# A change to a kernel

A Trainium2 kernel in raw Bass. Each change is traced through the code before it is run; then its result is given, and at the end why.

## The inputs

From the reference program:

~~~python
kernel_name = 'mk_seq_postln_d1_jaxref_r8_59decb'
_drawn_inputs = setup_inputs
def setup_inputs(seed: int=0):
    np.random.seed(seed)
    _w = jnp.asarray
    def _L0_attn_setup():
        import jax, jax.numpy as jnp
        import numpy as np
        B, T, D = (2, 256, 512)
        H, KVH = (32, 8)
        HD = D // H
        key = jax.random.key(seed)
        ks = jax.random.split(key, 5)
        s = 0.02
        return {'x': jax.random.normal(ks[0], (B, T, D), dtype=jnp.float32), 'Wq': jax.random.normal(ks[1], (D, D), dtype=jnp.float32) * s, 'bq': jnp.zeros((D,), dtype=jnp.float32), 'Wk': jax.random.normal(ks[2], (D, KVH * HD), dtype=jnp.float32) * s, 'bk': jnp.zeros((KVH * HD,), dtype=jnp.float32), 'Wv': jax.random.normal(ks[3], (D, KVH * HD), dtype=jnp.float32) * s, 'bv': jnp.zeros((KVH * HD,), dtype=jnp.float32), 'Wo': jax.random.normal(ks[4], (D, D), dtype=jnp.float32) * s, 'bo': jnp.zeros((D,), dtype=jnp.float32)}
    _L0_attn_in = _L0_attn_setup()
    def _L0_ffn_setup():
        import jax, jax.numpy as jnp
        import numpy as np
        HIDDEN = 512
        INTER = 1376
        def _ternary_quantize(w):
            scale = jnp.mean(jnp.abs(w))
            return jnp.clip(jnp.round(w / scale), -1.0, 1.0) * scale
        key = jax.random.key(seed)
        kx, kg, ku, kd = jax.random.split(key, 4)
        x = jax.random.normal(kx, (2, 256, HIDDEN), dtype=jnp.float32)
        w_gate = _ternary_quantize(jax.random.normal(kg, (INTER, HIDDEN), dtype=jnp.float32) * 0.02)
        w_up = _ternary_quantize(jax.random.normal(ku, (INTER, HIDDEN), dtype=jnp.float32) * 0.02)
        w_down = _ternary_quantize(jax.random.normal(kd, (HIDDEN, INTER), dtype=jnp.float32) * 0.02)
        return {'x': x, 'w_gate': w_gate, 'w_up': w_up, 'w_down': w_down}
    _L0_ffn_in = _L0_ffn_setup()
    _d = {'L0_attn_x': _L0_attn_in['x'], 'L0_attn_Wq': _L0_attn_in['Wq'], 'L0_attn_bq': _L0_attn_in['bq'], 'L0_attn_Wk': _L0_attn_in['Wk'], 'L0_attn_bk': _L0_attn_in['bk'], 'L0_attn_Wv': _L0_attn_in['Wv'], 'L0_attn_bv': _L0_attn_in['bv'], 'L0_attn_Wo': _L0_attn_in['Wo'], 'L0_attn_bo': _L0_attn_in['bo'], 'L0_ffn_w_gate': _L0_ffn_in['w_gate'], 'L0_ffn_w_up': _L0_ffn_in['w_up'], 'L0_ffn_w_down': _L0_ffn_in['w_down']}
    _x0 = _d['L0_attn_x']
    _d['L0_attn_x'] = jax.random.normal(jax.random.fold_in(jax.random.key(seed), 1), (4, 256, 512), dtype=_x0.dtype)
    del _x0
    return _d
def setup_inputs(seed=0):
    import zlib
    import numpy as np
    out = dict(_drawn_inputs(seed))
    spreads = {'L0_attn_bq': (0.0, 0.8),
     'L0_attn_bk': (0.0, 0.8),
     'L0_attn_bv': (0.0, 0.1),
     'L0_attn_bo': (0.0, 0.1)}
    factors = {'L0_attn_Wq': 8.0, 'L0_attn_Wk': 8.0}
    for name, (base, spread) in spreads.items():
        noise = np.random.default_rng([zlib.crc32(name.encode()), seed]).standard_normal(out[name].shape)
        drawn = base * np.exp(spread * noise) if base else spread * noise
        out[name] = jnp.asarray(drawn.astype(out[name].dtype))
    for name, factor in factors.items():
        out[name] = (out[name] * factor).astype(out[name].dtype)
    return out
~~~

## The kernel

This version passes the check below. Parts that the changes do not touch are left out, as marked.

~~~python
from contextlib import ExitStack
import concourse.bass as bass
from concourse import mybir
ALU = mybir.AluOpType
ACT = mybir.ActivationFunctionType
AX = mybir.AxisListType
F32 = mybir.dt.float32
F32R = mybir.dt.float32r
BF16 = mybir.dt.bfloat16
I16 = mybir.dt.int16
I32 = mybir.dt.int32
P = 128
WARM_UP = 7
BANK = 512
LN_EPS = 1e-5
MASKED = -1e30
ROUND_TO_INT = 1.5 * 2.0 ** 23
TRUNC_OFFSET = 0.5 - 2.0 ** -13
ABS_12_BITS = 0x7FFFF000
def layer(nc, xT, x_tok, w_qkv, b_qkv, w_o, b_o, w_gate_up, w_down, out):
    D, N = xT.shape
    T = 256
    HD = 16
    H = D // HD
    KV = (w_qkv.shape[1] - D) // 2 // HD
    REP = H // KV
    NB = N // T
    TT = N // P
    C = D // P
    I_TILES = w_down.shape[0]
    HALF = N // 2
    TTH = TT // 2
    STEPS = NB * KV
    UNIT = 4
    UH = UNIT * REP
    KVD = KV * HD
    QKV = D + 2 * KVD
    W4 = 4 * HD
    EXTRA = 3 * HD
    LAG2, LAGV, LAGT = 6, 7, 8
    SCALE = float(HD) ** -0.5
    assert REP == 4 and C == 4 and T == 2 * P and QKV == 768
    ctx = ExitStack()
    with ctx:
        def keep(name, shape, dt):
            return ctx.enter_context(nc.sbuf_tensor(name, shape, dt))
        def sem(name):
            return ctx.enter_context(nc.semaphore(name))
        bank = [ctx.enter_context(nc.psum_tensor(f"bank{i}", [P, BANK], F32)) for i in range(8)]
        identity = keep("identity", [P, P], F32)
        identity_bf = keep("identity_bf", [P, P], BF16)
        later_keys = keep("later_keys", [P, REP, P], BF16)
        early_queries = keep("early_queries", [P, REP, P], BF16)
        bo_rows = keep("bo_rows", [P, D], F32)
        stats = keep("stats", [P, 2, 6], F32)
        mean_var = keep("mean_var", [P, TT, 2], F32)
        std = keep("std", [P, TT], F32)
        rstd = keep("rstd", [P, TT], F32)
        eps_col = keep("eps_col", [P, 1], F32)
        def in_turn(stack):
            return lambda name, shape, dt: stack.enter_context(nc.sbuf_tensor(name, shape, dt))
        with ExitStack() as first:
            sb = in_turn(first)
            o_tok = sb("o_tok", [P, TT, D], F32)
            with ExitStack() as attention:
                sb = in_turn(attention)
                wh = sb("wqkv_hi", [P, C, QKV], F32R)
                wl = sb("wqkv_lo", [P, C, QKV], F32R)
                xh = sb("xT_hi", [P, C, HALF], F32R)
                xl = sb("xT_lo", [P, C, HALF], F32R)
                qkv_rows = sb("qkv_rows", [P, 2, QKV], F32)
                q_stack = sb("q_stack", [P, 2, H, W4], F32)
                k_stack = sb("k_stack", [P, 2, KV, W4], F32)
                bqkv_rows = sb("bqkv_rows", [P, QKV], F32)
                QT = sb("QT", [P, H // 2, HALF], F32R)
                KT = sb("KT", [P, 2, KV, HALF], F32R)
                v_ones = sb("v_ones", [P, TT, KV, 2 * HD], F32)
                probs = sb("probs", [P, 2, 3, REP, P], F32)
                neg_max = sb("neg_max", [P, 2, 2, UH], F32)
                max_rows = sb("max_rows", [UH, 2, 2, T], F32R)
                o_cols = sb("o_cols", [P, 2, T], F32)
# ... lines 82 to 89 left out
        with ExitStack() as ffn:
# ... lines 91 to 95 left out
            ol = sb("oT_lo", [P, 2, C, P], F32R)
            gu_raw = sb("gate_up_raw", [P, 2, 2, C, P], F32)
            wd_raw = sb("w_down_raw", [P, 2, D], F32)
            y = sb("y", [P, 2, D], F32)
            x1h = sb("x1T_hi", [P, C, N], F32R)
            x1l = sb("x1T_lo", [P, C, N], F32R)
            inter_q = sb("inter_q", [P, I_TILES, N], F32R)
            silu_g = sb("silu_g", [P, 2, BANK], F32)
            val = sb("val", [P, 2, BANK], F32)
            mag = sb("mag", [P, 2, BANK], F32)
            floor_mag = sb("floor_mag", [P, 2, BANK], I16)
            sign = sb("sign", [P, 2, BANK], BF16)
            q_int = sb("q_int", [P, 2, BANK], BF16)
            guh = sb("gate_up_hi", [P, 2, 2, C, P], F32R)
            gul = sb("gate_up_lo", [P, 2, 2, C, P], F32R)
        w_in = [sem(f"w_in{c}") for c in range(C)]
        x_in = [sem(f"x_in{c}") for c in range(C)]
        xb_in = sem("xb_in")
        x2_in, bias_in, max_in, wo_in, x1_in = sem("x2_in"), sem("bias_in"), sem("max_in"), sem("wo_in"), sem("x1_in")
        raw_in = [sem("raw_in0"), sem("raw_in1")]
        stored = [sem("stored0"), sem("stored1")]
        consts, zeroed = sem("consts"), sem("zeroed")
        w_hi, w_lo, x_hi, x_lo, x2_lo = sem("w_hi"), sem("w_lo"), sem("x_hi"), sem("x_lo"), sem("x2_lo")
        q_done, kv_done = sem("q_done"), sem("kv_done")
        q_biased, kv_biased = sem("q_biased"), sem("kv_biased")
        q_hi, k_hi, q_lo, k_lo, v_in = sem("q_hi"), sem("k_hi"), sem("q_lo"), sem("k_lo"), sem("v_in")
        stack_t = sem("stack_t")
        t_act, t_dve = sem("t_act"), sem("t_dve")
        s0_done, s1_done, max0, max1 = sem("s0_done"), sem("s1_done"), sem("max0"), sem("max1")
        max_t, max_hi, max_lo = sem("max_t"), sem("max_hi"), sem("max_lo")
        st_done, exp_done, pv_done = sem("st_done"), sem("exp_done"), sem("pv_done")
        o_out, o_t, sum_inv, o_norm = sem("o_out"), sem("o_t"), sem("sum_inv"), sem("o_norm")
        wo_hi, wo_lo, x_bo = sem("wo_hi_s"), sem("wo_lo_s"), sem("x_bo")
        ot_done, ot_hi, ot_lo, wo_done = sem("ot_done"), sem("ot_hi"), sem("ot_lo"), sem("wo_done")
        y_done, var_done, std_done, x1_done = sem("y_done"), sem("var_done"), sem("std_done"), sem("x1_done")
        x1_t, x1_hi, x1_lo = sem("x1_t"), sem("x1_hi"), sem("x1_lo")
        gu_hi, gu_lo, wd_hi, wd_lo = sem("gu_hi"), sem("gu_lo"), sem("wd_hi"), sem("wd_lo")
        gate_done, up_done, silu_done, val_done = sem("gate_done"), sem("up_done"), sem("silu_done"), sem("val_done")
        sign_done, inter_done = sem("sign_done"), sem("inter_done")
        down_done, dmag_done, dsign_done = sem("down_done"), sem("dmag_done"), sem("dsign_done")
        var2_done, std2_done, out_done = sem("var2_done"), sem("std2_done"), sem("out_done")
        dve_step = sem("dve_step")
        TR = H // 2 // 4 + 1
        def copied_by(tt):
            if tt in (2, 3):
                return (0, 1, 2, 3, TR - 1), (TR - 1,)
            return ((1, 3, TR - 1), (0, 2, TR - 1)) if tt >= TTH else ((0, 2, TR - 1), (1, 3, TR - 1))
        def copies(engine, tt, j=TR - 1):
            return sum(len(copied_by(t)[engine]) for t in range(tt)) + copied_by(tt)[engine].index(j) + 1
        qkv_behind = {2: 4, 4: 5}
        stacks_behind = {0: 2, 1: 3}
        for b in range(2, NB):
            for k in range(2):
                if b > 2:
                    qkv_behind[KV * b - 7 + k] = 2 * b + k
                stacks_behind[KV * b - 3 + k] = 2 * b + k
        assert LAG2 <= KV - 2
        WO_AT = range(26, 26 + C)
        GU_AT = range(30, 32)
        project_behind = {STEPS + 1 + k: k for k in range(TT - 2)}
        def at(s):
            return s // KV, s % KV, s // KV % (NB // 2)
        def qkv_banks(tt):
            return {1: (3, 4), 2: (5, 6), 3: (3, 4), 4: (3, 4), 5: (5, 6)}.get(tt, (0, 1))
        def ring(tt):
            return (5, 6, 7) if tt in (1, 2, 3) else (1, 2, 0)
        def ot_bank(tt):
            return 7 if tt == TT - 1 else 0
        def down_part(n):
            if n < TT - 1:
                return n, 0, slice(0, D), bank[4 + n % 4][:, :]
            half = n - (TT - 1)
            return TT - 1, half, slice(half * D // 2, (half + 1) * D // 2), bank[(7, 3)[half]][:, 0:D // 2]
        PAIRED = (I_TILES - 1) // 2
        def out_of_bank(copy, tt, j, done, half):
            tok = slice(tt % TTH * P, tt % TTH * P + P)
            src = bank[ring(tt)[j % 3]][:, :].rearrange("p (k q) -> p k q", k=4)
            if j < TR - 1:
                copy(QT[:, 4 * j:4 * j + 4, tok], src).then_inc(done, 1)
            else:
                keys = slice(W4 * half, W4 * half + W4)
                copy(KT[0:W4, 0, half:KV:2, tok], src[keys])
                copy(KT[W4:P, 1, half:KV:2, tok], src[keys]).then_inc(done, 1)
        block = ctx.enter_context(nc.Block())
        @block.sync
        def _(sp):
            for c in range(C):
                sp.dma_start(w_raw[:, c, :], w_qkv[c * P:(c + 1) * P, :]).then_inc(w_in[c], 16)
                sp.dma_start(x_raw[:, c, 0:T], xT[c * P:(c + 1) * P, 0:T]).then_inc(x_in[c], 16)
            sp.dma_start(x_raw[:, :, T:HALF], xT[:, T:HALF].rearrange("(c p) n -> p c n", p=P)).then_inc(xb_in, 16)
            sp.dma_start(bqkv_rows[:, :], b_qkv.partition_broadcast(P)).then_inc(bias_in, 16)
            sp.dma_start(bo_rows[:, :], b_o.partition_broadcast(P)).then_inc(bias_in, 16)
            sp.wait_ge(x_lo, C + 1)
            sp.wait_ge(x_hi, C + 1)
            sp.dma_start(x_raw[:, :, :], xT[:, HALF:N].rearrange("(c p) n -> p c n", p=P)).then_inc(x2_in, 16)
            def maxima(u):
                b, g0 = u * UNIT // KV, u * UNIT % KV
                cols = slice(b % 2 * T, b % 2 * T + T)
                sp.wait_ge(max_lo, u + 1)
                sp.wait_ge(max_hi, u + 1)
                for j in range(2):
                    for r in range(2):
                        row = W4 * j + EXTRA + r
                        sp.dma_start(QT[row:row + 1, 2 * g0:2 * g0 + UH // 2, cols].bitcast(F32),
                                     max_rows[j:UH:2, u % 2, r, :].bitcast(F32)).then_inc(max_in, 16)
            for u in range(STEPS // UNIT - 2):
                maxima(u)
            sp.wait_ge(stack_t, TR * TT)
            sp.dma_start(wo_raw[:, :, :], w_o.rearrange("(c p) n -> p c n", p=P)).then_inc(wo_in, 16)
            sp.dma_start(x1[:, :, :], x_tok.rearrange("(t p) d -> p t d", p=P)).then_inc(x1_in, 16)
            def weights(t, slot):
                sp.dma_start(gu_raw[:, slot], w_gate_up[t]).then_inc(raw_in[slot], 16)
                sp.dma_start(wd_raw[:, slot], w_down[t]).then_inc(raw_in[slot], 16)
            weights(0, 0)
            weights(1, 1)
            for u in range(STEPS // UNIT - 2, STEPS // UNIT):
                maxima(u)
            with sp.Fori(1, PAIRED) as i:
                for k in range(2):
                    for split in (gu_hi, gu_lo, wd_hi, wd_lo):
                        sp.wait_ge(split, 2 * i + (k - 1))
                    weights(2 * i + k, k)
            for split in (gu_hi, gu_lo, wd_hi, wd_lo):
                sp.wait_ge(split, I_TILES - 2)
            weights(I_TILES - 1, 0)
            for tt in range(TT):
                sp.wait_ge(out_done, tt + 1)
                sp.dma_start(out[tt * P:(tt + 1) * P, :], y[:, tt % 2, :]).then_inc(stored[tt % 2], 16)
            for k in range(2):
                sp.wait_ge(stored[k], 16 * TT // 2)
        @block.gpsimd
        def _(pool):
            nc.gpsimd.memset(identity[:, :], 0.0).then_inc(zeroed, 1)
            nc.gpsimd.memset(identity_bf[:, :], 0.0).then_inc(zeroed, 1)
            nc.gpsimd.memset(later_keys[:, :, :], 0.0).then_inc(zeroed, 1)
            nc.gpsimd.memset(early_queries[:, :, :], 0.0).then_inc(zeroed, 1)
            pool.wait_ge(zeroed, 4)
            for m in (identity, identity_bf):
                nc.gpsimd.affine_select(out=m[:, :], in_=m[:, :], compare_op=ALU.not_equal, fill=1.0, base=0,
                                        pattern=[[-1, P]], channel_multiplier=1).then_inc(consts, 1)
            for m, sign_of_key in ((later_keys, -1), (early_queries, 1)):
                nc.gpsimd.affine_select(out=m[:, :, :], in_=m[:, :, :], compare_op=ALU.is_ge, fill=MASKED, base=0,
                                        pattern=[[0, REP], [sign_of_key, P]],
                                        channel_multiplier=-sign_of_key).then_inc(consts, 1)
            nc.gpsimd.memset(q_stack[:, :, :, EXTRA:W4], 0.0).then_inc(consts, 1)
            nc.gpsimd.memset(k_stack[:, :, :, EXTRA:EXTRA + 2], 1.0).then_inc(consts, 1)
            nc.gpsimd.memset(k_stack[:, :, :, EXTRA + 2:W4], 0.0).then_inc(consts, 1)
            nc.gpsimd.memset(eps_col[:, :], LN_EPS).then_inc(consts, 1)
            nc.gpsimd.memset(v_ones[:, :, :, HD:2 * HD], 1.0).then_inc(consts, 1)
            pool.wait_ge(consts, 9)
            nc.gpsimd.memset(KT[W4:P, 0, :, :].bitcast(F32), 0.0).then_inc(consts, 1)
            pool.wait_ge(consts, 10)
            nc.gpsimd.memset(KT[0:W4, 1, :, :].bitcast(F32), 0.0).then_inc(consts, 1)
            pool.wait_ge(consts, 11)
            def stack_lo(tt):
                par = tt % 2
                pool.wait_ge(q_hi, tt + 1)
                q = qkv_rows[:, par, 0:D].rearrange("p (h d) -> p h d", d=HD)
                nc.gpsimd.tensor_tensor(q_stack[:, par, :, 2 * HD:EXTRA].bitcast(F32R), q,
                                        q_stack[:, par, :, 0:HD], ALU.subtract).then_inc(q_lo, 1)
                pool.wait_ge(k_hi, tt + 1)
                k = qkv_rows[:, par, D:D + KVD].rearrange("p (h d) -> p h d", d=HD)
                nc.gpsimd.tensor_tensor(k_stack[:, par, :, HD:2 * HD].bitcast(F32R), k,
                                        k_stack[:, par, :, 0:HD], ALU.subtract).then_inc(k_lo, 1)
            for tt in range(TT):
                stack_lo(tt)
                if tt == TTH - 1:
                    for c in range(C):
                        pool.wait_ge(x_hi, C + 1 + c + 1)
                        nc.gpsimd.tensor_tensor(xl[:, c, :], x_raw[:, c, :], xh[:, c, :].bitcast(F32),
                                                ALU.subtract).then_inc(x2_lo, 1)
            for c in range(C):
                pool.wait_ge(wo_hi, c + 1)
                nc.gpsimd.tensor_tensor(wol[:, c, :], wo_raw[:, c, :], woh[:, c, :].bitcast(F32),
                                        ALU.subtract).then_inc(wo_lo, 1)
            pool.wait_ge(x1_in, 16)
            pool.wait_ge(bias_in, 32)
            for tt in range(TT):
                nc.gpsimd.tensor_tensor(x1[:, tt, :], x1[:, tt, :], bo_rows[:, :], ALU.add).then_inc(x_bo, 1)
            def gate_up_lo(t, slot):
                pool.wait_ge(gu_hi, t + 1)
                nc.gpsimd.tensor_tensor(gul[:, slot], gu_raw[:, slot], guh[:, slot].bitcast(F32),
                                        ALU.subtract).then_inc(gu_lo, 1)
            def down_lo(t, slot):
                pool.wait_ge(wd_hi, t + 1)
                nc.gpsimd.tensor_tensor(wdl[:, t, :], wd_raw[:, slot, :], wdh[:, t, :].bitcast(F32),
                                        ALU.subtract).then_inc(wd_lo, 1)
            for split_lo in (gate_up_lo, down_lo):
                for t in range(2):
                    split_lo(t, t)
            with pool.Fori(1, PAIRED) as i:
                for k in range(2):
                    gate_up_lo(2 * i + k, k)
                    down_lo(2 * i + k, k)
            gate_up_lo(I_TILES - 1, 0)
            down_lo(I_TILES - 1, 0)
        @block.tensor
        def _(pe):
            def mm(out, lhsT, rhs, start, stop, shared=False):
                return nc.tensor.matmul(out, lhsT, rhs, start=start, stop=stop, skip_group_check=shared)
            def wait_copied(tt, j=TR - 1):
                if j in copied_by(tt)[0]:
                    pe.wait_ge(t_act, copies(0, tt, j))
                if j in copied_by(tt)[1]:
                    pe.wait_ge(t_dve, copies(1, tt, j))
            def qkv(*tiles):
                parts = ((slice(0, D), q_done), (slice(D, QKV), kv_done))
                for c in range(C):
                    if 0 in tiles:
                        pe.wait_ge(w_hi, c + 1)
                        pe.wait_ge(w_lo, c + 1)
                        pe.wait_ge(x_hi, c + 1)
                        pe.wait_ge(x_lo, c + 1)
                    if 2 in tiles and c == 0:
                        pe.wait_ge(x_hi, C + 1)
                        pe.wait_ge(x_lo, C + 1)
                    if TTH in tiles:
                        pe.wait_ge(x_hi, C + 1 + c + 1)
                        pe.wait_ge(x2_lo, c + 1)
                    for tt in tiles:
                        tok = slice(tt % TTH * P, tt % TTH * P + P)
                        for part, (cols, done) in enumerate(parts):
                            o = bank[qkv_banks(tt)[part]][:, 0:cols.stop - cols.start]
                            mm(o, xh[:, c, tok], wh[:, c, cols], c == 0, False)
                            mm(o, xh[:, c, tok], wl[:, c, cols], False, False)
                            last = mm(o, xl[:, c, tok], wh[:, c, cols], False, c == C - 1)
                            if c == C - 1:
                                last.then_inc(done, 1)
            def transpose_stacks(tt):
                par = tt % 2
                for j in range(TR):
# ... lines 327 to 332 left out
                    for k in range(4):
                        if j < TR - 1:
                            src = q_stack[:, par, 2 * (4 * j + k):2 * (4 * j + k) + 2, :].rearrange("p h r -> p (h r)")
                        else:
                            src = k_stack[:, par, 2 * k:2 * k + 2, :].rearrange("p h r -> p (h r)")
                        last = nc.tensor.transpose(bank[ring(tt)[j % 3]][:, k * P:(k + 1) * P], src, identity[:, :])
                    last.then_inc(stack_t, 1)
            def scores0(s):
# ... lines 341 to 350 left out
                keys = slice(bh * T, bh * T + P)
                mm(bank[0][:, :], identity_bf[:, :], later_keys[:, :, :].rearrange("p h k -> p (h k)"), True, False, True)
                for c in range(2):
                    last = mm(bank[0][:, c * T:(c + 1) * T], QT[:, 2 * g + c, keys], KT[:, :, g, keys], False, c == 1, True)
                last.then_inc(s0_done, 1)
            def scores1(s):
# ... lines 357 to 362 left out
                for c in range(2):
                    if s:
                        pe.wait_ge(max1, 2 * s - 1 + c)
                    mm(bank[1 + c][:, :], QT[:, 2 * g + c, bh * T + P:bh * T + T], KT[:, :, g, bh * T:bh * T + T],
                       True, False, True)
                    mm(bank[1 + c][:, :].rearrange("p (h k) -> p h k", h=2)[:, :, P:T], identity_bf[:, :],
                       later_keys[:, 0:2, :], False, True, True).then_inc(s1_done, 1)
            def transpose_maxima(u):
                pe.wait_ge(max1, 2 * UNIT * (u + 1))
                pe.wait_ge(max0, UNIT * (u + 1))
                if o_transposed[0]:
                    pe.wait_ge(o_norm, o_transposed[0])
                elif u == 0:
                    wait_copied(TTH - 1)
                for qt in range(2):
                    last = nc.tensor.transpose(bank[7][0:UH, qt * P:(qt + 1) * P], neg_max[:, u % 2, qt, :], identity[:, :])
                last.then_inc(max_t, 1)
            def scores_t(s):
# ... lines 381 to 383 left out
                for a in range(2):
                    if s:
                        pe.wait_ge(exp_done, 3 * (s - 1) + a + 1)
                    elif a == 0:
                        pe.wait_ge(kv_biased, 6)
                    mm(bank[3 + a][:, :], KT[:, a, g, bh * T:bh * T + P], q, True, False, True)
                    mm(bank[3 + a][:, :].rearrange("p (h c q) -> p h c q", h=2, c=2)[:, :, 0, :], identity_bf[:, :],
                       early_queries[:, 0:2, :], False, True, True).then_inc(st_done, 1)
                if s:
                    pe.wait_ge(exp_done, 3 * s)
                mm(bank[5][:, :], identity_bf[:, :], early_queries[:, :, :].rearrange("p h q -> p (h q)"), True, False, True)
                for a in range(2):
                    last = mm(bank[5][:, a * T:(a + 1) * T], KT[:, a, g, bh * T + P:bh * T + T], q[:, :, P:T], False, a == 1, True)
                last.then_inc(st_done, 1)
            def pv(s):
                b, g, bh = at(s)
                pe.wait_ge(exp_done, 3 * (s + 1))
                if s:
                    pe.wait_ge(o_out, s)
                for j in range(REP):
                    mm(bank[6][32 * j:32 * j + 32, 0:T], v_ones[:, 2 * b, g, :], probs[:, s % 2, 0:3:2, j, :], True, False, True)
                for j in range(REP):
                    last = mm(bank[6][32 * j:32 * j + 32, P:T], v_ones[:, 2 * b + 1, g, :], probs[:, s % 2, 1, j, :],
                              False, True, True)
                last.then_inc(pv_done, 1)
            o_transposed, max_transposed = [0], [0]
            def transpose_o(s):
                pe.wait_ge(o_out, s + 1)
                pe.wait_ge(max_lo, max_transposed[0])
                if s:
                    pe.wait_ge(o_norm, s)
                for qt in range(2):
                    last = nc.tensor.transpose(bank[7][:, qt * P:(qt + 1) * P], o_cols[:, s % 2, qt * P:(qt + 1) * P],
                                               identity[:, :])
                last.then_inc(o_t, 1)
                o_transposed[0] = s + 1
            def transpose_ot(tt):
                if tt == TT - 1:
                    pe.wait_ge(ot_lo, tt - 1)
                elif tt:
                    pe.wait_ge(ot_lo, tt)
                else:
                    pe.wait_ge(max0, STEPS)
                    pe.wait_ge(max1, 2 * STEPS)
# ... lines 428 to 434 left out
            def project(tt):
                pe.wait_ge(ot_hi, tt + 1)
                pe.wait_ge(ot_lo, tt + 1)
                if tt >= 2:
                    pe.wait_ge(y_done, tt - 1)
                o = bank[1 + tt % 2][:, :]
                for c in range(C):
                    mm(o, oh[:, tt % 2, c, :], woh[:, c, :], c == 0, False)
                    mm(o, oh[:, tt % 2, c, :], wol[:, c, :], False, False)
                    last = mm(o, ol[:, tt % 2, c, :], woh[:, c, :], False, c == C - 1)
                last.then_inc(wo_done, 1)
            def transpose_x1(tt):
                pe.wait_ge(x1_done, tt + 1)
                if tt == 0:
                    pe.wait_ge(exp_done, 3 * STEPS)
                    pe.wait_ge(o_out, STEPS)
                if tt >= 4:
                    pe.wait_ge(x1_lo, tt - 3)
                for c in range(C):
                    last = nc.tensor.transpose(bank[3 + tt % 4][:, c * P:(c + 1) * P], x1[:, tt, c * P:(c + 1) * P],
                                               identity[:, :])
                last.then_inc(x1_t, 1)
            pe.wait_ge(consts, 4)
            for _ in range(WARM_UP):
                mm(bank[7][:, :], identity_bf[:, :], later_keys[:, :, :].rearrange("p h k -> p (h k)"), True, True)
            qkv(0, 1)
            qkv(2)
            pe.wait_ge(consts, 11)
            pe.wait_ge(q_biased, 1)
            pe.wait_ge(kv_biased, 1)
            transpose_stacks(0)
            pe.wait_ge(q_biased, 3)
            pe.wait_ge(kv_biased, 3)
            transpose_stacks(1)
            qkv(3)
            for i in range(STEPS + LAGT):
                behind = max(qkv_behind.get(i - 1, 0), stacks_behind.get(i - 1, 0)) >= TTH and i > LAG2
                if i < STEPS:
                    scores0(i)
                    if behind:
                        scores_t(i - LAG2)
                    scores1(i)
                if i and i % UNIT == 0 and i < STEPS:
                    transpose_maxima(i // UNIT - 1)
                    max_transposed[0] = i // UNIT
                if LAG2 <= i < STEPS + LAG2 and not behind:
# ... lines 481 to 494 left out
                if i in qkv_behind:
# ... lines 496 to 498 left out
                    elif qkv_behind[i] == 4:
                        pe.wait_ge(kv_biased, 4)
                    else:
                        wait_copied(3)
                    qkv(qkv_behind[i])
                if i in stacks_behind:
                    tt = stacks_behind[i]
                    if tt >= TTH:
                        pe.wait_ge(max0, i + 1)
                        pe.wait_ge(max1, 2 * (i + 1))
                    else:
                        wait_copied(tt - 1)
                    transpose_stacks(tt)
# ... lines 512 to 520 left out
            def gate_up(k, unit, between=None):
                slot, tok = k // 2, slice(k % 2 * HALF, k % 2 * HALF + HALF)
                for m, (free, done) in enumerate(((silu_done, gate_done), (val_done, up_done))):
# ... lines 524 to 526 left out
                    for c in range(C):
                        mm(o, guh[:, slot, m, c, :], x1h[:, c, tok], c == 0, False)
                        mm(o, guh[:, slot, m, c, :], x1l[:, c, tok], False, False)
                        last = mm(o, gul[:, slot, m, c, :], x1h[:, c, tok], False, c == C - 1)
                        if between and (m, c) == (1, 1):
                            between()
                    last.then_inc(done, 1)
            def transpose_second_half():
                for tt in range(TTH, TT):
                    transpose_x1(tt)
            for k in range(4):
# ... lines 538 to 545 left out
                if k % 2 == 0:
                    pe.wait_ge(gu_hi, k // 2 + 1)
                    pe.wait_ge(gu_lo, k // 2 + 1)
                gate_up(k, None, transpose_second_half if k == 0 else None)
            with pe.Fori(1, PAIRED) as i:
                for k in range(4):
# ... lines 552 to 562 left out
            for n in range(TT + 1):
# ... lines 564 to 567 left out
                for t in range(I_TILES):
                    if n % TTH == 0 and t >= I_TILES - 2:
                        pe.wait_ge(inter_done, min(2 * t + 1 + n // TTH, 2 * I_TILES))
                    mm(o, inter_q[:, t, tok], wdh[:, t, cols], t == 0, False)
                    last = mm(o, inter_q[:, t, tok], wdl[:, t, cols], False, t == I_TILES - 1)
                last.then_inc(down_done, 1)
        @block.scalar
        def _(act):
            def split_x(chunks, tok):
                nc.scalar.copy(xh[:, chunks, tok], x_raw[:, chunks, tok]).then_inc(x_hi, 1)
# ... lines 578 to 584 left out
            def stack_hi(tt):
# ... lines 586 to 588 left out
                else:
                    act.wait_ge(consts, 11)
                act.wait_ge(q_biased, tt + 1)
                q = qkv_rows[:, par, 0:D].rearrange("p (h d) -> p h d", d=HD)
# ... lines 593 to 598 left out
            def copy_stacks(tt):
                for j in copied_by(tt)[0]:
                    act.wait_ge(stack_t, TR * tt + j + 1)
                    out_of_bank(nc.scalar.copy, tt, j, t_act, 0)
            def o_hi(tt):
                act.wait_ge(ot_done, tt + 1)
                if tt >= 2:
                    act.wait_ge(wo_done, tt - 1)
                nc.scalar.copy(oh[:, tt % 2].rearrange("p c q -> p (c q)"), bank[ot_bank(tt)][:, :]).then_inc(ot_hi, 1)
# ... lines 608 to 620 left out
            def copy_o(e):
                act.wait_ge(pv_done, e + 1)
                if e >= 2:
                    act.wait_ge(o_t, e - 1)
                nc.scalar.copy(o_cols[:, e % 2, :], bank[6][:, 0:T]).then_inc(o_out, 1)
            def split_gate_up(slot, free=None):
                if free is not None:
                    act.wait_ge(up_done, free)
                nc.scalar.copy(guh[:, slot], gu_raw[:, slot]).then_inc(gu_hi, 1)
            def deviation(first, last, var, done):
                act.wait_ge(var, last)
                nc.scalar.activation(std[:, first:last], mean_var[:, first:last, 1], ACT.Sqrt,
                                     bias=eps_col[:, 0:1]).then_inc(done, 1)
# ... lines 634 to 664 left out
            def x1_high(tt):
                act.wait_ge(x1_t, tt + 1)
                nc.scalar.copy(x1h[:, :, tt * P:(tt + 1) * P],
                               bank[3 + tt % 4][:, :].rearrange("p (c q) -> p c q", c=C)).then_inc(x1_hi, 1)
# ... lines 669 to 676 left out
            def split_down(t, slot):
                nc.scalar.copy(wdh[:, t, :], wd_raw[:, slot, :]).then_inc(wd_hi, 1)
            def silu_sign(k, unit):
                act.wait_ge(gate_done, unit + 1)
                if not (isinstance(unit, int) and unit < 2):
                    act.wait_ge(inter_done, unit - 1)
                nc.scalar.activation(silu_g[:, k % 2, :], bank[2 * k][:, :], ACT.Silu, scale=1.0 / 128).then_inc(silu_done, 1)
                act.wait_ge(val_done, unit + 1)
                nc.scalar.activation(sign[:, k % 2, :], val[:, k % 2, :], ACT.Sign).then_inc(sign_done, 1)
# ... lines 686 to 718 left out
        def _(dve):
            steps = [0]
            def then(ins, base=0):
                ins.then_inc(dve_step, 1)
                steps[0] += 1
                dve.wait_ge(dve_step, base + steps[0])
            def split_x(n, chunks, tok):
                dve.wait_ge(x_hi, n + 1)
                nc.vector.tensor_tensor(xl[:, chunks, tok], x_raw[:, chunks, tok], xh[:, chunks, tok].bitcast(F32),
                                        ALU.subtract).then_inc(x_lo, 1)
            for c in range(C):
                dve.wait_ge(w_hi, c + 1)
                nc.vector.tensor_tensor(wl[:, c, :], w_raw[:, c, :], wh[:, c, :].bitcast(F32), ALU.subtract).then_inc(w_lo, 1)
                split_x(c, c, slice(0, T))
            split_x(C, slice(0, C), slice(T, HALF))
# ... lines 734 to 748 left out
            def copy_stacks(tt):
                if tt == 0:
                    dve.wait_ge(consts, 11)
                for j in copied_by(tt)[1]:
                    dve.wait_ge(stack_t, TR * tt + j + 1)
                    out_of_bank(nc.vector.tensor_copy, tt, j, t_dve, 1)
            def maxima0(s):
                u, v = s // UNIT % 2, s % UNIT
                if s // UNIT >= 2 and v == 0:
                    dve.wait_ge(max_t, s // UNIT - 1)
                dve.wait_ge(s0_done, s + 1)
                nc.vector.tensor_reduce(neg_max[:, u, 0, REP * v:REP * (v + 1)],
                                        bank[0][:, :].rearrange("p (h k) -> p h k", h=REP),
                                        AX.X, ALU.max, negate=True).then_inc(max0, 1)
            def maxima1(s):
                u, v = s // UNIT % 2, s % UNIT
                for a in range(2):
                    dve.wait_ge(s1_done, 2 * s + a + 1)
                    nc.vector.tensor_reduce(neg_max[:, u, 1, REP * v + 2 * a:REP * v + 2 * a + 2],
                                            bank[1 + a][:, :].rearrange("p (h k) -> p h k", h=2),
                                            AX.X, ALU.max, negate=True).then_inc(max1, 1)
            def split_maxima(m):
                dve.wait_ge(max_t, m + 1)
                if m >= 2:
                    dve.wait_ge(max_in, 64 * (m - 1))
                nc.vector.tensor_copy(max_rows[:, m % 2, 0, :], bank[7][0:UH, 0:T]).then_inc(max_hi, 1)
                dve.wait_ge(max_hi, m + 1)
                nc.vector.tensor_tensor(max_rows[:, m % 2, 1, :], bank[7][0:UH, 0:T],
                                        max_rows[:, m % 2, 0, :].bitcast(F32), ALU.subtract).then_inc(max_lo, 1)
            def normalise_o(e):
                b, g, _ = at(e)
                o = bank[7][:, 0:2 * P].rearrange("p (t h r) -> p t h r", t=2, h=REP)
                dve.wait_ge(o_t, e + 1)
                nc.vector.reciprocal(inv_sum[:, :, :], o[:, :, :, HD]).then_inc(sum_inv, 1)
                dve.wait_ge(sum_inv, e + 1)
                nc.vector.tensor_tensor(
                    o_tok[:, 2 * b:2 * b + 2, g * REP * HD:(g + 1) * REP * HD].rearrange("p t (h d) -> p t h d", d=HD),
                    o[:, :, :, 0:HD], inv_sum[:, :, :].unsqueeze(3).to_broadcast([P, 2, REP, HD]),
                    ALU.mult).then_inc(o_norm, 1)
            def o_lo(tt):
                dve.wait_ge(ot_hi, tt + 1)
                nc.vector.tensor_tensor(ol[:, tt % 2].rearrange("p c q -> p (c q)"), bank[ot_bank(tt)][:, :],
                                        oh[:, tt % 2].rearrange("p c q -> p (c q)").bitcast(F32),
                                        ALU.subtract).then_inc(ot_lo, 1)
            def add_residual(tt):
                dve.wait_ge(wo_done, tt + 1)
                dve.wait_ge(x_bo, tt + 1)
                nc.vector.tensor_tensor(x1[:, tt, :], bank[1 + tt % 2][:, :], x1[:, tt, :], ALU.add).then_inc(y_done, 1)
            def attention_moments(tt):
                dve.wait_ge(y_done, tt + 1)
                moments(x1[:, tt, :], tt, var_done)
            def moments(y, n, done):
                then(nc.vector.bn_stats(stats[:, 0, :], y))
                nc.vector.bn_aggr(mean_var[:, n, :], stats[:, 0, :]).then_inc(done, 1)
            def normalise(dst, y, n, done):
                nc.vector.tensor_scalar(dst, y, mean_var[:, n, 0:1], rstd[:, n:n + 1],
                                        ALU.subtract, ALU.mult).then_inc(done, 1)
            def low_x1(n):
                tok = slice(n * P, (n + 1) * P)
                dve.wait_ge(x1_hi, n + 1)
                nc.vector.tensor_tensor(x1l[:, :, tok], bank[3 + n % 4][:, :].rearrange("p (c q) -> p c q", c=C),
                                        x1h[:, :, tok].bitcast(F32), ALU.subtract).then_inc(x1_lo, 1)
            for tt in range(3):
                bias_qkv(tt)
# ... lines 813 to 815 left out
            for i in range(STEPS + LAGT):
# ... lines 817 to 824 left out
                if i == STEPS + LAGT - 2:
                    dve.wait_ge(std_done, 1)
                    then(nc.vector.reciprocal(rstd[:, 0:TTH], std[:, 0:TTH]))
                    normalise(x1[:, 0, :], x1[:, 0, :], 0, x1_done)
                if i >= LAGT:
                    normalise_o(i - LAGT)
                if i == STEPS + LAGT - 2:
                    normalise(x1[:, 1, :], x1[:, 1, :], 1, x1_done)
                if i in qkv_behind:
                    bias_qkv(qkv_behind[i])
# ... lines 835 to 839 left out
            for tt in range(2, TTH):
                normalise(x1[:, tt, :], x1[:, tt, :], tt, x1_done)
            o_lo(TT - 2)
            o_lo(TT - 1)
# ... lines 844 to 850 left out
            dve.wait_ge(std_done, 2)
            then(nc.vector.reciprocal(rstd[:, TTH:TT], std[:, TTH:TT]))
            for tt in range(TTH, TT):
                normalise(x1[:, tt, :], x1[:, tt, :], tt, x1_done)
            for tt in range(TTH, TT):
                low_x1(tt)
            def magnitude(k, src, cols=slice(0, BANK)):
                return nc.vector.tensor_scalar(mag[:, k, cols].bitcast(I32), src.bitcast(I32), ABS_12_BITS, None,
                                               ALU.bitwise_and)
            def floor_magnitude(k, base=0, cols=slice(0, BANK)):
                then(nc.vector.tensor_scalar(floor_mag[:, k, cols], mag[:, k, cols], TRUNC_OFFSET, 128.0, ALU.subtract, ALU.min), base)
            def quantise(k, t, unit, base=0):
                dve.wait_ge(up_done, unit + 1)
                dve.wait_ge(silu_done, unit + 1)
                nc.vector.tensor_tensor(val[:, k % 2, :], silu_g[:, k % 2, :], bank[2 * k + 1][:, :], ALU.mult).then_inc(val_done, 1)
                dve.wait_ge(val_done, unit + 1)
                then(magnitude(k % 2, val[:, k % 2, :]), base)
                floor_magnitude(k % 2, base)
                dve.wait_ge(sign_done, unit + 1)
                then(nc.vector.tensor_tensor(q_int[:, k % 2, :], floor_mag[:, k % 2, :], sign[:, k % 2, :], ALU.mult), base)
                nc.vector.tensor_scalar(inter_q[:, t, k % 2 * HALF:(k % 2 + 1) * HALF], q_int[:, k % 2, :], 127.0, 128.0,
                                        ALU.min, ALU.mult).then_inc(inter_done, 1)
            for k in range(4):
                quantise(k, k // 2, k)
            before = steps[0]
            PER_PAIR = 4 * 3
            with dve.Fori(1, PAIRED - 1) as i:
                for k in range(4):
                    quantise(k, 2 * i + k // 2, 4 * i + k, PER_PAIR * i - PER_PAIR)
            assert steps[0] == before + PER_PAIR
            steps[0] = before + PER_PAIR * (PAIRED - 2)
            for k in range(4):
                quantise(k, 2 * (PAIRED - 1) + k // 2, 4 * (PAIRED - 1) + k)
            for k in range(2):
                quantise(k, I_TILES - 1, 4 * PAIRED + k)
            def add_down(n):
                tt, half, cols, src = down_part(n)
                k = tt % 2
                dve.wait_ge(down_done, n + 1)
                magnitude(k, src, cols).then_inc(dmag_done, 1)
                dve.wait_ge(dmag_done, n + 1)
                floor_magnitude(k, 0, cols)
                dve.wait_ge(dsign_done, n + 1)
                then(nc.vector.tensor_tensor(q_int[:, k, cols], floor_mag[:, k, cols], sign[:, k, cols], ALU.mult))
                if tt >= 2 and half == 0:
                    dve.wait_ge(stored[k], 16 * (tt // 2))
                then(nc.vector.scalar_tensor_tensor(out=y[:, k, cols], in0=q_int[:, k, cols], scalar=127.0,
                                                    in1=x1[:, tt, cols], op0=ALU.min, op1=ALU.add))
                then(nc.vector.bn_stats(stats[:, half, :], y[:, k, cols]))
            for tt in range(TT):
                k = tt % 2
                add_down(tt)
                if tt == TT - 1:
                    add_down(TT)
                nc.vector.bn_aggr(mean_var[:, tt, :], stats[:, 0:1 + tt // (TT - 1), :]).then_inc(var2_done, 1)
                dve.wait_ge(std2_done, tt + 1)
                then(nc.vector.reciprocal(rstd[:, tt:tt + 1], std[:, tt:tt + 1]))
                normalise(y[:, k, :], y[:, k, :], tt, out_done)
def kernel(L0_attn_x, L0_attn_Wq, L0_attn_bq, L0_attn_Wk, L0_attn_bk, L0_attn_Wv, L0_attn_bv, L0_attn_Wo, L0_attn_bo,
           L0_ffn_w_gate, L0_ffn_w_up, L0_ffn_w_down):
    import numpy as np
    import concourse.bacc as bacc
    from concourse.bass_utils import run_bass_kernel_spmd
    x = np.asarray(L0_attn_x)
    batches, tokens, width = x.shape
    x_tok = x.reshape(batches * tokens, width)
    gate, up, down = (np.asarray(w) for w in (L0_ffn_w_gate, L0_ffn_w_up, L0_ffn_w_down))
    inner = gate.shape[0]
    tiles = -(-inner // P)
    chunks = width // P
    def inner_tiles(w):
        padded = np.zeros((tiles * P, width), w.dtype)
        padded[:inner] = w
        return padded.reshape(tiles, P, chunks, P).transpose(0, 3, 2, 1)
    down_t = np.zeros((tiles * P, width), down.dtype)
    down_t[:inner] = down.T
    arrays = {
        "xT": x_tok.T,
        "x_tok": x_tok,
        "w_qkv": np.concatenate([np.asarray(w) for w in (L0_attn_Wq, L0_attn_Wk, L0_attn_Wv)], axis=1),
        "b_qkv": np.concatenate([np.asarray(b) for b in (L0_attn_bq, L0_attn_bk, L0_attn_bv)]),
        "w_o": np.asarray(L0_attn_Wo),
        "b_o": np.asarray(L0_attn_bo),
        "w_gate_up": np.stack([inner_tiles(gate), inner_tiles(up)], axis=2),
        "w_down": down_t.reshape(tiles, P, width),
    }
    arrays = {name: np.ascontiguousarray(a) for name, a in arrays.items()}
    nc = bacc.Bacc("TRN2", target_bir_lowering=False, num_devices=1)
    args = [nc.dram_tensor(name, a.shape, mybir.dt.from_np(a.dtype), kind="ExternalInput").ap() for name, a in arrays.items()]
    args.append(nc.dram_tensor("out", x_tok.shape, mybir.dt.from_np(x_tok.dtype), kind="ExternalOutput").ap())
    layer(nc, *args)
    got = run_bass_kernel_spmd(nc, [arrays], core_ids=[0]).results[0]["out"]
    return got.reshape(x.shape)
~~~

## The check

Each version is built for the chip and then run in the instruction-level simulator with its race detector on. The run must end, and the outputs must be finite and agree with the reference within bounds. A version can fail by a data race, a semaphore race, a deadlock, NaN or inf, wrong values, a read of memory that it has not written, or a refusal by the build. The simulator fills memory that was never written with NaN and refuses most reads of bytes that still belong to an earlier tile.

## Change 1, to the kernel above

~~~diff
--- before.py
+++ after.py
@@ -10,7 +10,7 @@
 I16 = mybir.dt.int16
 I32 = mybir.dt.int32
 P = 128
-WARM_UP = 7
+WARM_UP = 13
 BANK = 512
 LN_EPS = 1e-5
 MASKED = -1e30
@@ -57,6 +57,7 @@
         std = keep("std", [P, TT], F32)
         rstd = keep("rstd", [P, TT], F32)
         eps_col = keep("eps_col", [P, 1], F32)
+        zeros = keep("zeros", [P, BANK], BF16)
         def in_turn(stack):
             return lambda name, shape, dt: stack.enter_context(nc.sbuf_tensor(name, shape, dt))
         with ExitStack() as first:
@@ -114,7 +115,7 @@
         x2_in, bias_in, max_in, wo_in, x1_in = sem("x2_in"), sem("bias_in"), sem("max_in"), sem("wo_in"), sem("x1_in")
         raw_in = [sem("raw_in0"), sem("raw_in1")]
         stored = [sem("stored0"), sem("stored1")]
-        consts, zeroed = sem("consts"), sem("zeroed")
+        consts, zeroed, zeros_set = sem("consts"), sem("zeroed"), sem("zeros_set")
         w_hi, w_lo, x_hi, x_lo, x2_lo = sem("w_hi"), sem("w_lo"), sem("x_hi"), sem("x_lo"), sem("x2_lo")
         q_done, kv_done = sem("q_done"), sem("kv_done")
         q_biased, kv_biased = sem("q_biased"), sem("kv_biased")
@@ -134,6 +135,7 @@
         sign_done, inter_done = sem("sign_done"), sem("inter_done")
         down_done, dmag_done, dsign_done = sem("down_done"), sem("dmag_done"), sem("dsign_done")
         var2_done, std2_done, out_done = sem("var2_done"), sem("std2_done"), sem("out_done")
+        last_out_done = sem("last_out_done")
         dve_step = sem("dve_step")
         TR = H // 2 // 4 + 1
         def copied_by(tt):
@@ -219,12 +221,16 @@
                 sp.wait_ge(split, I_TILES - 2)
             weights(I_TILES - 1, 0)
             for tt in range(TT):
-                sp.wait_ge(out_done, tt + 1)
+                if tt < TT - 1:
+                    sp.wait_ge(out_done, tt + 1)
+                else:
+                    sp.wait_ge(last_out_done, 1)
                 sp.dma_start(out[tt * P:(tt + 1) * P, :], y[:, tt % 2, :]).then_inc(stored[tt % 2], 16)
             for k in range(2):
                 sp.wait_ge(stored[k], 16 * TT // 2)
         @block.gpsimd
         def _(pool):
+            nc.gpsimd.memset(zeros[:, :], 0.0).then_inc(zeros_set, 1)
             nc.gpsimd.memset(identity[:, :], 0.0).then_inc(zeroed, 1)
             nc.gpsimd.memset(identity_bf[:, :], 0.0).then_inc(zeroed, 1)
             nc.gpsimd.memset(later_keys[:, :, :], 0.0).then_inc(zeroed, 1)
@@ -289,6 +295,10 @@
                     down_lo(2 * i + k, k)
             gate_up_lo(I_TILES - 1, 0)
             down_lo(I_TILES - 1, 0)
+            for tt in range(TT - 1):
+                pool.wait_ge(std2_done, tt + 1)
+                nc.gpsimd.tensor_scalar(y[:, tt % 2, :], y[:, tt % 2, :], mean_var[:, tt, 0:1], std[:, tt:tt + 1],
+                                        ALU.subtract, ALU.divide).then_inc(out_done, 1)
         @block.tensor
         def _(pe):
             def mm(out, lhsT, rhs, start, stop, shared=False):
@@ -454,9 +464,9 @@
                     last = nc.tensor.transpose(bank[3 + tt % 4][:, c * P:(c + 1) * P], x1[:, tt, c * P:(c + 1) * P],
                                                identity[:, :])
                 last.then_inc(x1_t, 1)
-            pe.wait_ge(consts, 4)
+            pe.wait_ge(zeros_set, 1)
             for _ in range(WARM_UP):
-                mm(bank[7][:, :], identity_bf[:, :], later_keys[:, :, :].rearrange("p h k -> p (h k)"), True, True)
+                mm(bank[7][:, :], zeros[:, 0:P], zeros[:, :], True, True)
             qkv(0, 1)
             qkv(2)
             pe.wait_ge(consts, 11)
@@ -903,9 +913,9 @@
                 if tt == TT - 1:
                     add_down(TT)
                 nc.vector.bn_aggr(mean_var[:, tt, :], stats[:, 0:1 + tt // (TT - 1), :]).then_inc(var2_done, 1)
-                dve.wait_ge(std2_done, tt + 1)
-                then(nc.vector.reciprocal(rstd[:, tt:tt + 1], std[:, tt:tt + 1]))
-                normalise(y[:, k, :], y[:, k, :], tt, out_done)
+            dve.wait_ge(std2_done, TT)
+            then(nc.vector.reciprocal(rstd[:, tt:tt + 1], std[:, tt:tt + 1]))
+            normalise(y[:, k, :], y[:, k, :], tt, last_out_done)
 def kernel(L0_attn_x, L0_attn_Wq, L0_attn_bq, L0_attn_Wk, L0_attn_bk, L0_attn_Wv, L0_attn_bv, L0_attn_Wo, L0_attn_bo,
            L0_ffn_w_gate, L0_ffn_w_up, L0_ffn_w_down):
     import numpy as np
~~~

### Trace

**Step 1. The hunks in order.**
- `WARM_UP` goes from 7 to 13: the count of PE warm-up matmuls into `bank[7]`.
- `zeros`, [128, 512] BF16, is added to the kept tensors.
- `zeros_set` and `last_out_done` are new semaphores.
- The SP store loop waits on `out_done` for tt 0 to 6 and on `last_out_done` for tt 7.
- Pool gets `memset(zeros)` at its head.
- Pool gets a tail loop for tt 0 to 6: it waits on `std2_done`, then does a `tensor_scalar` in place on `y[:, tt % 2, :]`, reading `mean_var` and `std` and incrementing `out_done`.
- PE waits `zeros_set >= 1` instead of `consts >= 4`, and the warm-up operands become `zeros`.
- The DVE tail moves the `std2_done` wait, the reciprocal and `normalise` out of the loop, so they run for the last tile only.

**Step 2. Does the extra space fit?** `zeros` costs 512*2 = 1024 bytes per partition. The kept tensors now total 512+256+1024+1024+2048+48+64+32+32+4+1024 = 6068 bytes. The printed attention tensors with `o_tok` come to 179456. `w_raw` and `x_raw`, whose declarations are left out, hold 12288 and 8192 by their use, which gives about 206000 in all. The Trainium skill's SBUF page gives about 208 KiB usable, or 212992 bytes. The placement of the FFN tensors is partly left out, so no full total can be formed there. The growth is 1 KiB. `zeros` is allocated before both stacks, so both shift by the same amount and their aliasing with each other is unchanged.

**Step 3. Semaphore count.** The declarations sum to 82, and two more make 84, against 256 in hardware.

**Step 4. Are the warm-up matmuls ordered and legal?** `memset(zeros[:, :], 0.0).then_inc(zeros_set, 1)` is the only writer, and `pe.wait_ge(zeros_set, 1)` comes before all 13. The stationary operand is [128,128] bf16, the moving operand is [128,512] bf16, and the output is one full 2 KiB fp32 bank. All 13 use start and stop and write finite zeros. The `zeroed` count stays at 4 because the new memset has its own semaphore, so `pool.wait_ge(zeroed, 4)` still means the four old memsets.

The next writers of bank 7 are also on PE: `transpose_stacks(1)` to `transpose_stacks(3)` through ring (5, 6, 7), then `transpose_maxima`. The other engines read what these write only after `stack_t` or `max_t`, increments attached to later PE instructions. Matmuls complete in program order, so nothing collides.

**Step 5. What did `consts >= 4` guard besides the warm-up?** It covered `identity`, `identity_bf`, `later_keys` and `early_queries`. After the warm-up come `qkv(0, 1)` and `qkv(2)`, which read only `xh`, `xl`, `wh` and `wl` behind their own waits. The first identity read is in `transpose_stacks(0)`, after `pe.wait_ge(consts, 11)`. Every score matmul follows that line too. The removed wait leaves nothing open.

**Step 6. The Pool tail, tt = 0.** Pool reads y slot 0, `mean_var[:, 0, 0:1]` and `std[:, 0]`. DVE writes y by `then(scalar_tensor_tensor)`, waits for it, runs `then(bn_stats)`, then `bn_aggr` increments `var2_done`. ACT's `deviation` waits on that count and increments `std2_done` from the Sqrt. Pool waits `std2_done >= 1`, so all three operands have landed. The ACT call sites are left out, but the old DVE loop needed `std2_done` at tt+1 for each tt, so one increment per tile is what the passing code relied on.

Middle trip, tt = 3: slot 1, `std2_done >= 4`, `out_done` becomes 4, and SP's tt = 3 store waits for 4. Last Pool trip, tt = 6: slot 0, `std2_done >= 7`, `out_done` becomes 7. SP's last wait on it is 7. Tile 7 uses `last_out_done >= 1`, incremented once by DVE. Each semaphore has a single incrementing engine, so no count can be met by a stranger.

**Step 7. Can DVE overwrite a y slot that Pool or a store still uses?** DVE now runs ahead of Pool. Tile 2 writes slot 0 only after `dve.wait_ge(stored[k], 16 * (tt // 2))`, i.e. stored[0] >= 16. Store 0 is issued after `out_done >= 1`, so Pool has finished tile 0. Tile 7 needs stored[1] >= 48, that is stores 1, 3 and 5. Part n = 8 has half 1 and follows the same wait on the same engine. Slots 0 and 1 differ in bytes, so Pool on tile 0 and DVE on tile 1 do not meet. Two stores never overlap on one `stored` semaphore, since the later tile's y exists only after the earlier full count.

**Step 8. Which hazards did the removed `std2_done` wait close?** It had held DVE until `bn_aggr` finished.
- `stats[:, 0, :]` is rewritten by the next tile's `bn_stats`. In between, DVE runs `magnitude` and waits on `dmag_done`, then several `then` waits, all for instructions behind `bn_aggr`. The skill's PSUM page calls the VectorE queue strict FIFO, so a completed later instruction leaves no earlier read pending.
- `mean_var` and `std` have one column per tile. DVE or ACT writing column tt+1 beside Pool reading column tt is disjoint.
- `sign[:, k]` is written by ACT in left-out lines. The old DVE order required `deviation(tt)` before it went on to tile tt+1. That deviation still waits on `var2_done`, which follows the `q_int` read, so a sign write for tt+2 placed behind it stays ordered.
- The PE bank-reuse waits in the down loop are left out. If they name `dmag_done` or `dsign_done`, those are unchanged; if `out_done`, a count of up to 7 still arrives.

**Step 9. Deadlock?** Pool reaches its tail after the last `down_lo`, which needs only `wd_hi`. DVE tile 2 waits for store 0, which waits for Pool 0, then ACT 0, then `var2_done` 1, which DVE issued already. At tile 7 the chain reaches back to tile 5. No cycle forms.

**Step 10. Is the Pool instruction legal and right?** All operands are SBUF fp32: y, plus two [P, 1] scalars of one dtype. The Trainium skill does not list which ALU operations GpSimd takes; divide there is the remaining build risk. The value is (y - mean) / std with std = sqrt(var + eps), matching subtract then multiply by the reciprocal. Input and output share partitions, so no Q7 core reads another's.

**Step 11. The DVE epilogue.** After the loop, `tt` is 7 and `k` is 1. The wait is `std2_done >= 8`, `then(reciprocal)` fills `rstd[:, 7:8]`, and `normalise` reads `mean_var[:, 7]`, finished before the Sqrt could run. SP stores slot 1 after `last_out_done`. The final stored counts are 4*16 = 64 per slot, matching `16 * TT // 2`.

**Step 12. Weighing.** No fault followed from the printed lines. The riskiest new access is Pool's in-place update of `y[:, tt % 2, :]` beside a DVE that runs ahead. `dve.wait_ge(stored[k], 16 * (tt // 2))`, together with SP's `out_done` wait, closes it. The forecast is a pass, with small doubts over the Pool divide and the unseen waits.

Verdict before the run: it passes the check (chance of passing: 88 in 100).

### Result

The version was refused by the build.

~~~text
AssertionError: tensor_scalar on nc.gpsimd: op0=subtract and op1=divide must each be one of bypass, add, subtract, mult, max, min, is_equal, is_gt, is_ge, is_le, is_lt, the Pool engine's TENSOR_SCALAR op set (neuron-cc: NCC_IXCG966 "Instruction engine check failed (Pool)"; a bit-vector op pair is a Vector-engine-only form there, NCC_IBIR766). not_equal and the bit-vector ops run on nc.vector.tensor_scalar; divide, pow, mod and abs_max on neither engine's tensor_scalar
  line 951, in kernel: layer(nc, *args)
  line 231, in layer: @block.gpsimd
  line 300, in _: nc.gpsimd.tensor_scalar(y[:, tt % 2, :], y[:, tt % 2, :], mean_var[:, tt, 0:1], std[:, tt:tt + 1],
~~~

## Trying a fix

Step 10 left the Pool divide as a build risk, and the message confirms it: `op1=divide` is outside Pool's TENSOR_SCALAR set, and VectorE's `tensor_scalar` takes none either. `ALU.divide` at line 300 must become `ALU.mult` by `rstd`, whose columns 0 to 6 DVE must fill and signal.

~~~diff
--- before.py
+++ after.py
@@ -136,5 +136,5 @@
         down_done, dmag_done, dsign_done = sem("down_done"), sem("dmag_done"), sem("dsign_done")
         var2_done, std2_done, out_done = sem("var2_done"), sem("std2_done"), sem("out_done")
-        last_out_done = sem("last_out_done")
+        last_out_done, rstd2_done = sem("last_out_done"), sem("rstd2_done")
         dve_step = sem("dve_step")
         TR = H // 2 // 4 + 1
@@ -297,7 +297,7 @@
             down_lo(I_TILES - 1, 0)
             for tt in range(TT - 1):
-                pool.wait_ge(std2_done, tt + 1)
-                nc.gpsimd.tensor_scalar(y[:, tt % 2, :], y[:, tt % 2, :], mean_var[:, tt, 0:1], std[:, tt:tt + 1],
-                                        ALU.subtract, ALU.divide).then_inc(out_done, 1)
+                pool.wait_ge(rstd2_done, tt + 1)
+                nc.gpsimd.tensor_scalar(y[:, tt % 2, :], y[:, tt % 2, :], mean_var[:, tt, 0:1], rstd[:, tt:tt + 1],
+                                        ALU.subtract, ALU.mult).then_inc(out_done, 1)
         @block.tensor
         def _(pe):
@@ -914,4 +914,7 @@
                     add_down(TT)
                 nc.vector.bn_aggr(mean_var[:, tt, :], stats[:, 0:1 + tt // (TT - 1), :]).then_inc(var2_done, 1)
+                if tt:
+                    dve.wait_ge(std2_done, tt)
+                    nc.vector.reciprocal(rstd[:, tt - 1:tt], std[:, tt - 1:tt]).then_inc(rstd2_done, 1)
             dve.wait_ge(std2_done, TT)
             then(nc.vector.reciprocal(rstd[:, tt:tt + 1], std[:, tt:tt + 1]))
~~~

Subtract and mult are both in the printed set. DVE fills `rstd` columns 0 to 6 one tile late, giving seven increments for Pool's seven waits. The reciprocal for tile tt follows `add_down(tt + 1)` and precedes the store wait in `add_down(tt + 2)`, so no cycle forms. Its `std2_done` wait also orders y and `mean_var` before Pool. One semaphore is added and no space. Left-out ACT and PE waits, which the refused build never exercised, remain the main doubt. Chance of passing: 85 in 100.

The patched version passed the check.

The run confirms that the build accepts Pool's subtract and mult pair and that the outputs pass with the late reciprocals; the patched version was not run on a chip. It cures the fault and keeps Pool's normalisation, but DVE gives up part of its lead: `dve.wait_ge(std2_done, tt)` returns, one tile late. The phrase "`ALU.divide` at line 300" above the patch is off: line 300 opens the call, and `ALU.divide` is on the next line.

## Why change 1 failed

The build checks `op0` and `op1` of a Pool `tensor_scalar` separately against a fixed set, while `layer` traces the Pool block; no wait, slot or value takes part. The rule comes from the message. Before the change the lines were safe because DVE took `reciprocal` of `std` and `normalise` used `ALU.subtract, ALU.mult`, and Pool had no `tensor_scalar` at all.

On a chip. The build refuses this version, so no program exists and nothing reaches a chip.

The trace in hindsight. Step 10 went wrong. It reached the right operation and wrote "divide there is the remaining build risk", then went on to check the formula, and step 12 let the risk stand as a small doubt. An open question about legality was treated as nearly closed.

The printed code gave a warning. Each printed normalisation avoids division: `then(nc.vector.reciprocal(rstd[:, 0:TTH], std[:, 0:TTH]))` feeds a `tensor_scalar` with `ALU.subtract, ALU.mult`, and `normalise_o` also takes a reciprocal and multiplies. No printed line before the change uses `ALU.divide`, and the change replaced a reciprocal already in place. That is a hint; the op set itself stands in the message.

Step 12 then ranked the in-place update of `y` as the riskiest access and the divide below it. The other recounts hold: 6068 and 179456 bytes, 84 semaphores, final `stored` counts of 64. The ordering argued in steps 6 to 9 was not run for the refused version. The patched version passed with Pool's in-place update and the `stored` waits unchanged, but its DVE waits for `std2_done` one tile late, so that pass tests the freer order of step 8 only in part.

To carry over. When a change moves a `tensor_scalar` to Pool or folds a reciprocal into it, check op0 and op1 each against the engine's allowed set before tracing any semaphore; `divide` is in neither Pool's nor the Vector engine's `tensor_scalar` set.
